# A change to a kernel

A Trainium2 kernel in raw Bass. Each change is traced through the code before it is run; then its result is given, and at the end why.

## The inputs

The reference program's inputs, by name, type and shape:

~~~text
r_input_ids: int32 [2048, 50]
r_input_mask: int32 [2048, 50]
L0_rec_emb_table: float32 [12501, 128]
L0_rec_gru_kernel: float32 [128, 384]
L0_rec_gru_rec_kernel: float32 [128, 384]
L0_rec_gru_bias: float32 [2, 384]
~~~

## The kernel

This version passes the check below.

~~~python
from contextlib import ExitStack
from dataclasses import dataclass
import concourse.bass as bass
from concourse import mybir
F32 = mybir.dt.float32
F32R = mybir.dt.float32r
I32 = mybir.dt.int32
U32 = mybir.dt.uint32
ALU = mybir.AluOpType
ACT = mybir.ActivationFunctionType
AX = mybir.AxisListType
P = 128
LANE = 512
HALF = LANE // 2
LANES = 4
CHUNK = 512
BANK = 512
BIG = 1.0e30
HUGE = 3.0e38
COPIES = 128
@dataclass
class Block:
    lane: int
    c0: int
    width: int
    t: int
    prev: int
    slots: list
    uses: list
    freed: int
    split: bool = False
    parts: int = 0
    vocab: int = -1
    front: range = range(0)
    behind: range = range(0)
    early: bool = False
@dataclass
class Pair:
    tile: int
    v0: int
    width: int
    parts: int
def schedule(T):
    a, b = [(lane, 0, HALF) for lane in range(LANES)], [(lane, HALF, HALF) for lane in range(LANES)]
    order = [a[0], a[1], b[0], b[1]] * T
    second = len(order)
    order += [a[2], b[2], a[3], a[2], b[2], b[3]] * (T // 2)
    third = len(order)
    order += [a[3], b[3]] * (T - T // 2)
    def units(g):
        if g < second:
            return 0, 0, False
        return 1, int(g >= third or (g - second) % 3 == 2), False
    return order, second, units, [range(0, 4), range(4, 6), range(6, 8)]
def plan(T, chunks):
    order, split_from, units, groups = schedule(T)
    RING = 8
    taken = [0] * (2 * LANES)
    latest = [-1] * (2 * LANES)
    filled, user = [0] * RING, [-1] * RING
    blocks, place = [], 0
    for g, (lane, c0, width) in enumerate(order):
        halves = range(2 * lane + c0 // HALF, 2 * lane + (c0 + width) // HALF)
        t = taken[halves[0]]
        assert all(taken[h] == t for h in halves)
        slots = [(place + i) % RING for i in range(len(halves))]
        place += len(halves)
        freed = max(user[s] for s in slots)
        for s in slots:
            filled[s] += 1
            user[s] = g
        blocks.append(Block(lane, c0, width, t, max(latest[h] for h in halves), slots, [filled[s] for s in slots], freed))
        blocks[g].split = g >= split_from and t > 0
        for h in halves:
            taken[h] += 1
            latest[h] = g
    assert all(n == T for n in taken)
    follower, parts = [None] * (2 * LANES), 0
    wanted = [False] * len(blocks)
    for g in reversed(range(len(blocks))):
        b = blocks[g]
        for h in range(2 * b.lane + b.c0 // HALF, 2 * b.lane + (b.c0 + b.width) // HALF):
            if follower[h] is None or blocks[follower[h]].split:
                wanted[g] = True
            follower[h] = g
    for g, b in enumerate(blocks):
        if wanted[g]:
            parts += 1
            b.parts = parts
    for i in range(len(chunks)):
        blocks[4 * i].vocab = i
    unit = 0
    for g, b in enumerate(blocks):
        front, behind, b.early = units(g)
        b.front, b.behind = range(unit, unit + front), range(unit + front, unit + front + behind)
        unit += front + behind
    assert unit % 2 == 0
    pairs = []
    for group in groups:
        for i, (v0, width) in enumerate(chunks):
            for h in group:
                parts = blocks[latest[h]].parts if i == 0 else 0
                for b in blocks:
                    if 2 * len(pairs) in (*b.front, *b.behind):
                        assert blocks.index(b) > max(latest[h], 4 * len(chunks) - 4)
                pairs.append(Pair(2 * h, v0, width, parts))
    assert len(pairs) == 2 * LANES * len(chunks)
    return blocks, pairs, unit // 2
def gru_logits(nc, ids, mask, emb, w_in, w_rec, bias, out):
    B, T = ids.shape
    V, H = emb.shape
    G = 3 * H
    NT = B // P
    TPL = LANE // P
    SETS = 2
    FULL = V // CHUNK
    REST = V - FULL * CHUNK
    TPC = CHUNK // P
    VP = V + V % 2
    SLOTS = 4
    STORES = 4
    PUTS = 4
    UPP = 2
    WHOLE = [(j, P) for j in range(TPC)]
    RAGGED = [(j, min(P, REST - j * P)) for j in range((REST + P - 1) // P)]
    CHUNKS = [(FULL * CHUNK, REST)] + [(c * CHUNK, CHUNK) for c in range(FULL)]
    FREEZE = V + COPIES
    assert H == P and B == LANES * LANE and len(RAGGED) == 2
    blocks, pairs, BESIDE = plan(T, CHUNKS)
    table = nc.dram_tensor("gate_table", [FREEZE + 1, G], F32).ap()
    out_v = out.rearrange("(p n) v -> p n v", n=NT)
    with ExitStack() as ctx:
        def sb(name, shape, dt=F32):
            return ctx.enter_context(nc.sbuf_tensor(name, shape, dt))
        def psum(name, shape):
            return ctx.enter_context(nc.psum_tensor(name, shape, F32))
        def sem(name):
            return ctx.enter_context(nc.semaphore(name))
        ident = sb("ident", [P, P], F32R)
        w_in_sb = sb("w_in_sb", [P, G])
        w_in_hi = sb("w_in_hi", [P, G], F32R)
        w_in_lo = sb("w_in_lo", [P, G], F32R)
        w_rec_sb = sb("w_rec_sb", [P, G])
        w_rec_hi = sb("w_rec_hi", [P, G], F32R)
        w_rec_lo = sb("w_rec_lo", [P, G], F32R)
        bias_sb = sb("bias_sb", [P, 2, 3])
        zr_bias = sb("zr_bias", [P, 2])
        warm = sb("warm", [P, SETS])
        nan_row = sb("nan_row", [P, NT])
        index = sb("index", [P, NT, T], U32)
        gathered = sb("gathered", [P, STORES, TPC, G], F32R)
        state = sb("state", [P, LANES, LANE])
        state_hi = sb("state_hi", [P, LANES, LANE], F32R)
        state_lo = sb("state_lo", [P, LANES, LANE], F32R)
        table_rows = sb("table_rows", [P, STORES, TPC, G])
        emb_rows = sb("emb_rows", [P, SLOTS, TPC, H])
        embT_hi = sb("embT_hi", [P, VP], F32R)
        embT_lo = sb("embT_lo", [P, VP], F32R)
        logits = sb("logits", [P, PUTS * UPP, CHUNK])
        length = sb("length", [P, NT])
        last = sb("last", [P, NT])
        wrap = sb("wrap", [P, NT])
        bad = sb("bad", [P, NT])
        copy_int = sb("copy_int", [P, 1], I32)
        copy_f = sb("copy_f", [P, 1])
        steps_sb = table_rows[:].rearrange("p k n g -> p (k n g)")[:, 0:3 * SETS * LANE].rearrange("p (a b c) -> p a b c", a=3, b=SETS)
        r_sb, cand, kept = steps_sb[:, 0], steps_sb[:, 1], steps_sb[:, 2]
        rowsT_hi = state_hi[:, 2:4]
        rowsT_lo = state_lo[:, 2:4]
        freeze_row = state[0:1, 2, 0:G]
        scratch = logits[:].rearrange("p n v -> p (n v)")
        ids_sb = scratch[:, 0:NT * T].bitcast(I32)
        mask_sb = scratch[:, NT * T:2 * NT * T].bitcast(I32)
        row_f = scratch[:, 2 * NT * T:3 * NT * T]
        flag_f = scratch[:, 3 * NT * T:4 * NT * T]
        t_int = scratch[:, 4 * NT * T:(4 * NT + 1) * T].bitcast(I32)
        t_f32 = scratch[:, (4 * NT + 1) * T:(4 * NT + 2) * T]
        z_ps = psum("z_ps", [P, SETS, BANK])
        r_ps = psum("r_ps", [P, SETS, BANK])
        c_ps = psum("c_ps", [P, SETS, BANK])
        x_ps = psum("x_ps", [P, 2, CHUNK])
        s_ids = sem("s_ids")
        s_w_in = sem("s_w_in")
        s_small = sem("s_small")
        s_zeroed = sem("s_zeroed")
        s_ident = sem("s_ident")
        s_iota = sem("s_iota")
        s_bias = sem("s_bias")
        s_w_in_parts = sem("s_w_in_parts")
        s_w_rec_parts = sem("s_w_rec_parts")
        s_math = sem("s_math")
        s_freeze_row = sem("s_freeze_row")
        s_freeze_out = sem("s_freeze_out")
        s_copies = sem("s_copies")
        s_emb = [sem(f"s_emb{s}") for s in range(SLOTS)]
        s_rowsT_ps = sem("s_rowsT_ps")
        s_rowsT_hi = sem("s_rowsT_hi")
        s_rowsT_lo = sem("s_rowsT_lo")
        s_proj = sem("s_proj")
        s_proj_dve = sem("s_proj_dve")
        s_proj_act = sem("s_proj_act")
        s_table = [sem(f"s_table{k}") for k in range(STORES)]
        s_gather = [sem(f"s_gather{s}") for s in range(2 * STORES)]
        s_turned = sem("s_turned")
        s_rec = sem("s_rec")
        s_z_in = sem("s_z_in")
        s_r = sem("s_r")
        s_z = sem("s_z")
        s_scaled = sem("s_scaled")
        s_cand = sem("s_cand")
        s_kept = sem("s_kept")
        s_new = sem("s_new")
        s_start = sem("s_start")
        s_state = sem("s_state")
        s_state_hi = sem("s_state_hi")
        s_state_lo = sem("s_state_lo")
        s_rows = sem("s_rows")
        s_rowsT = sem("s_rowsT")
        s_hi = sem("s_hi")
        s_lo = sem("s_lo")
        s_unit = sem("s_unit")
        s_copied = [sem(f"s_copied{j}") for j in range(UPP)]
        s_out = [sem(f"s_out{p}") for p in range(PUTS)]
        def tiles_at(i):
            return RAGGED if i == 0 else WHOLE
        def width_at(i):
            return CHUNKS[i][1]
        def rows_at(rows, i):
            return rows[bass.ds(CHUNKS[i][0], CHUNK), :].rearrange("(p n) h -> p n h", n=TPC)
        def ragged_rows(j, m):
            return slice(FULL * CHUNK + j * P, FULL * CHUNK + j * P + m)
        def tiles_made(i):
            before = 0 if i == 0 else len(RAGGED) + TPC * (i - 1)
            return before, before // 2
        def stores_of(k, i):
            return len(range(k, i, STORES)) + (len(RAGGED) - 1 if k == 0 and i > 0 else 0)
        def tile_rows(slot, n):
            return gathered[:, slot // 2, 2 * (slot % 2) + n]
        def tiles_of(b):
            first = b.lane * TPL + b.c0 // P
            return [(n, b.slots[n // 2], n % 2, first + n) for n in range(b.width // P)]
        def chunk_rows(i):
            return emb[bass.ds(CHUNKS[i][0], CHUNK), :].rearrange("(n p) h -> p n h", p=P)
        block = ctx.enter_context(nc.Block())
        @block.sync
        def _(sp):
            sp.dma_start(w_in_sb[:], w_in).then_inc(s_w_in, 16)
            def load_rows(i):
                s = i % SLOTS
                if i == 0:
                    for j, m in RAGGED:
                        sp.dma_start(emb_rows[0:m, 0, j, :], emb[ragged_rows(j, m), :]).then_inc(s_emb[0], 16)
                else:
                    sp.dma_start(emb_rows[:, s], rows_at(emb, i)).then_inc(s_emb[s], 16)
            def store_rows(i):
                k = i % STORES
                sp.wait_ge(s_proj_dve, tiles_made(i + 1)[1])
                sp.wait_ge(s_proj_act, tiles_made(i + 1)[1])
                if i > 0:
                    sp.dma_start(rows_at(table, i), table_rows[:, k]).then_inc(s_table[k], 16)
                    return
                for j, m in RAGGED:
                    sp.dma_start(table[ragged_rows(j, m), :], table_rows[0:m, 0, j, :]).then_inc(s_table[0], 16)
                j, m = RAGGED[-1]
                last_row = table_rows[m - 1:m, 0, j, :].rearrange("p (a g) -> p a g", a=1)
                sp.dma_start(table[V:V + COPIES, :].rearrange("(a n) g -> a n g", a=1),
                             last_row.to_broadcast([1, COPIES, G])).then_inc(s_copies, 16)
            for i in range(SLOTS):
                load_rows(i)
            sp.dma_start(ids_sb, ids.rearrange("(p n) t -> p (n t)", n=NT)).then_inc(s_ids, 16)
            sp.dma_start(mask_sb, mask.rearrange("(p n) t -> p (n t)", n=NT)).then_inc(s_ids, 16)
            sp.dma_start(w_rec_sb[:], w_rec).then_inc(s_small, 16)
            with nc.allow_non_contiguous_dma(reason="768 words of bias, once"):
                for k in range(2):
                    sp.dma_start(bias_sb[:, k, :], bias[k].rearrange("(g p) -> p g", p=P)).then_inc(s_small, 16)
            sp.wait_ge(s_freeze_row, 2)
            sp.dma_start(table[FREEZE:FREEZE + 1, :], freeze_row).then_inc(s_freeze_out, 16)
            for i in range(len(CHUNKS)):
                if i + SLOTS < len(CHUNKS):
                    sp.wait_ge(s_rowsT_ps, i + 1)
                    load_rows(i + SLOTS)
                store_rows(i)
            sp.wait_ge(s_rowsT_ps, len(CHUNKS))
            for j, m in RAGGED:
                sp.dma_start(emb_rows[0:m, 0, j, :], emb[ragged_rows(j, m), :]).then_inc(s_rows, 16)
            for i in range(1, len(CHUNKS)):
                sp.wait_ge(s_rowsT, i)
                sp.dma_start(emb_rows[:, 0], chunk_rows(i)).then_inc(s_rows, 16)
            for u, pair in enumerate(pairs):
                p = u % PUTS
                for j in range(UPP):
                    sp.wait_ge(s_copied[j], u + 1)
                sp.dma_start(out_v[:, pair.tile:pair.tile + UPP, bass.ds(pair.v0, pair.width)],
                             logits[:, p * UPP:(p + 1) * UPP, 0:pair.width]).then_inc(s_out[p], 16)
            for p in range(PUTS):
                sp.wait_ge(s_out[p], 16 * len(range(p, len(pairs), PUTS)))
        @block.gpsimd
        def _(pool):
            nc.gpsimd.memset(ident[:].bitcast(F32), 0.0).then_inc(s_zeroed, 1)
            nc.gpsimd.iota(t_int, pattern=[[1, T]], base=0, channel_multiplier=0).then_inc(s_iota, 1)
            nc.gpsimd.iota(copy_int[:], pattern=[[0, 1]], base=1, channel_multiplier=1).then_inc(s_iota, 1)
            pool.wait_ge(s_zeroed, 1)
            nc.gpsimd.affine_select(out=ident[:], in_=ident[:].bitcast(F32), compare_op=ALU.not_equal, fill=1.0, base=0,
                                    pattern=[[-1, P]], channel_multiplier=1).then_inc(s_ident, 1)
            if VP > V:
                nc.gpsimd.memset(embT_hi[:, V:VP].bitcast(F32), 0.0)
                nc.gpsimd.memset(embT_lo[:, V:VP].bitcast(F32), 0.0)
            for lane in range(2):
                nc.gpsimd.memset(state[:, lane], 0.0).then_inc(s_start, 1)
            for k in range(STORES):
                pool.wait_ge(s_table[k], 16 * stores_of(k, len(CHUNKS)))
            pool.wait_ge(s_freeze_out, 16)
            pool.wait_ge(s_copies, 16)
            pool.wait_ge(s_math, MATH_STEPS)
            for b in blocks:
                if b.freed >= 0:
                    pool.wait_ge(s_turned, b.freed + 1)
                for _, slot, n, tile in tiles_of(b):
                    nc.gpsimd.indirect_dma_start(
                        tile_rows(slot, n).bitcast(F32), None, table,
                        bass.IndirectOffsetOnAxis(ap=index[:, tile, b.t:b.t + 1], axis=0)).then_inc(s_gather[slot], 16)
        @block.tensor
        def _(pe):
            pe.wait_ge(s_ident, 1)
            def turn_rows(bank, slot, tiles):
                for j, m in tiles:
                    turned = nc.tensor.transpose(x_ps[:, bank, j * P:j * P + m], emb_rows[0:m, slot, j, :],
                                                 ident[0:m, 0:m].bitcast(F32))
                return turned
            def transpose_rows(i):
                pe.wait_ge(s_emb[i % SLOTS], 16 * (len(range(i % SLOTS, i + 1, SLOTS)) + (i % SLOTS == 0) * (len(RAGGED) - 1)))
                if i >= 2:
                    pe.wait_ge(s_rowsT_lo, i - 1)
                turn_rows(i % 2, i % SLOTS, tiles_at(i)).then_inc(s_rowsT_ps, 1)
            def project(i):
                pe.wait_ge(s_rowsT_lo, i + 1)
                for j, m in tiles_at(i):
                    if i > 0 and j < len(tiles_at(i - 1)):
                        pe.wait_ge((s_proj_dve, s_proj_act)[j % 2], tiles_made(i - 1)[1] + j // 2 + 1)
                    bank = (z_ps, r_ps)[j // 2][0:m, j % 2, 0:G]
                    high = rowsT_hi[:, i % 2, j * P:j * P + m]
                    low = rowsT_lo[:, i % 2, j * P:j * P + m]
                    nc.tensor.matmul(bank, high, w_in_hi[:], start=True, stop=False)
                    nc.tensor.matmul(bank, high, w_in_lo[:], start=False, stop=False)
                    nc.tensor.matmul(bank, low, w_in_hi[:], start=False, stop=True).then_inc(s_proj, 1)
            transpose_rows(0)
            transpose_rows(1)
            pe.wait_ge(s_w_in_parts, 2)
            for i in range(len(CHUNKS)):
                project(i)
                if i + 2 < len(CHUNKS):
                    transpose_rows(i + 2)
            pe.wait_ge(s_small, 16 * 3)
            pe.wait_ge(s_w_rec_parts, 2)
            pe.wait_ge(s_proj_dve, tiles_made(len(CHUNKS))[1])
            pe.wait_ge(s_proj_act, tiles_made(len(CHUNKS))[1])
            def add_rows(bank, b, gate, first):
                for n, slot, k, _ in tiles_of(b):
                    turned = nc.tensor.matmul(bank[:, n * P:(n + 1) * P].bitcast(F32R),
                                              tile_rows(slot, k)[:, gate * H:(gate + 1) * H],
                                              ident[:], is_transpose=True, start=(first and n == 0), stop=True,
                                              skip_group_check=True)
                return turned
            def add_state(bank, h, gate, first):
                return nc.tensor.matmul(bank, w_rec_sb[:, gate * H:(gate + 1) * H], h, start=first, stop=True,
                                        skip_group_check=True)
            def add_high(bank, high, gate, first):
                cols = slice(gate * H, (gate + 1) * H)
                nc.tensor.matmul(bank, w_rec_hi[:, cols], high, start=first, stop=True, skip_group_check=True)
                return nc.tensor.matmul(bank, w_rec_lo[:, cols], high, start=False, stop=True, skip_group_check=True)
            def add_low(bank, low, gate):
                return nc.tensor.matmul(bank, w_rec_hi[:, gate * H:(gate + 1) * H], low, start=False, stop=True,
                                        skip_group_check=True)
            def vocabulary(i):
                pe.wait_ge(s_rows, 16 * (len(RAGGED) + i))
                if i > 0:
                    pe.wait_ge(s_lo, i)
                turn_rows(0, 0, tiles_at(i)).then_inc(s_rowsT, 1)
            def unit(pair, j, bank):
                even = pair.width + pair.width % 2
                lane, n = (pair.tile + j) // TPL, (pair.tile + j) % TPL
                high = state_hi[:, lane, n * P:(n + 1) * P]
                low = state_lo[:, lane, n * P:(n + 1) * P]
                nc.tensor.matmul(bank[:, 0:even], high, embT_hi[:, bass.ds(pair.v0, even)], start=True, stop=False)
                nc.tensor.matmul(bank[:, 0:even], high, embT_lo[:, bass.ds(pair.v0, even)], start=False, stop=False)
                nc.tensor.matmul(bank[:, 0:even], low, embT_hi[:, bass.ds(pair.v0, even)],
                                 start=False, stop=True).then_inc(s_unit, 1)
            def unit_beside(w):
                u, j = w // UPP, w % UPP
                pair = pairs[u]
                if u == 0:
                    pe.wait_ge(s_lo, len(CHUNKS))
                else:
                    pe.wait_ge(s_copied[j], u)
                if pair.parts and j == 0:
                    pe.wait_ge(s_state_lo, pair.parts)
                unit(pair, j, x_ps[:, j])
            def step(g, b):
                h, high, low = (s[:, b.lane, b.c0:b.c0 + b.width] for s in (state, state_hi, state_lo))
                z_bank, r_bank, c_bank = (t[:, g % SETS, 0:b.width] for t in (z_ps, r_ps, c_ps))
                for slot, use in zip(b.slots, b.uses):
                    pe.wait_ge(s_gather[slot], 16 * 2 * use)
                pe.wait_ge(s_z, g + 1)
                add_rows(r_bank, b, 1, True)
                if b.t == 0:
                    pe.wait_ge(s_start, 2 if b.lane < 2 else 4)
                if g >= SETS:
                    pe.wait_ge(s_state, max(b.prev, g - SETS) + 1)
                if not b.split:
                    add_state(r_bank, h, 1, False).then_inc(s_rec, 1)
                    add_state(c_bank, h, 2, True).then_inc(s_rec, 1)
                    add_rows(z_bank, b, 0, True)
                    add_state(z_bank, h, 0, False).then_inc(s_z_in, 1)
                else:
                    pe.wait_ge(s_state_hi, blocks[b.prev].parts)
                    add_high(r_bank, high, 1, False)
                    add_high(c_bank, high, 2, True)
                    pe.wait_ge(s_state_lo, blocks[b.prev].parts)
                    add_low(r_bank, low, 1).then_inc(s_rec, 1)
                    add_low(c_bank, low, 2).then_inc(s_rec, 1)
                    add_rows(z_bank, b, 0, True)
                    add_high(z_bank, high, 0, False)
                    add_low(z_bank, low, 0).then_inc(s_z_in, 1)
                if b.vocab >= 0:
                    vocabulary(b.vocab)
                for w in b.front:
                    unit_beside(w)
                pe.wait_ge(s_scaled, g + 1)
                add_rows(c_bank, b, 2, False).then_inc(s_turned, 1)
                for w in b.behind:
                    unit_beside(w)
            for g, b in enumerate(blocks):
                step(g, b)
            for u in range(BESIDE, len(pairs)):
                i, pair = u - BESIDE, pairs[u]
                for j in range(UPP):
                    if i != 1:
                        pe.wait_ge(s_copied[j], u if i == 0 else u - 1)
                    if i == 1 and j == 0:
                        pe.wait_ge(s_state, len(blocks))
                    if pair.parts and j == 0:
                        pe.wait_ge(s_state_lo, pair.parts)
                    unit(pair, j, (x_ps, z_ps)[i % 2][:, j])
        @block.scalar
        def _(act):
            def table_high(i):
                act.wait_ge(s_rowsT_ps, i + 1)
                if i >= 2:
                    act.wait_ge(s_proj, tiles_made(i - 1)[0])
                nc.scalar.copy(rowsT_hi[:, i % 2, 0:width_at(i)], x_ps[:, i % 2, 0:width_at(i)]).then_inc(s_rowsT_hi, 1)
            def table_tiles(i):
                for j, m in tiles_at(i)[1::2]:
                    act.wait_ge(s_proj, tiles_made(i)[0] + j + 1)
                    if i >= STORES and j == 1:
                        act.wait_ge(s_table[i % STORES], 16 * stores_of(i % STORES, i))
                        if i == STORES:
                            act.wait_ge(s_copies, 16)
                    nc.scalar.copy(table_rows[0:m, i % STORES, j, :], (z_ps, r_ps)[j // 2][0:m, 1, 0:G]).then_inc(s_proj_act, 1)
            table_high(0)
            for i in range(len(CHUNKS)):
                if i + 1 < len(CHUNKS):
                    table_high(i + 1)
                table_tiles(i)
            act.wait_ge(s_bias, 1)
            for b in range(SETS):
                nc.scalar.activation(warm[:, b:b + 1], zr_bias[:, b:b + 1], ACT.Sigmoid).then_inc(s_z, 1)
            def high_part(i):
                v0, width = CHUNKS[i]
                act.wait_ge(s_rowsT, i + 1)
                nc.scalar.copy(embT_hi[:, bass.ds(v0, width)], x_ps[:, 0, 0:width]).then_inc(s_hi, 1)
            def copy_unit(u, j, bank):
                pair, p = pairs[u], u % PUTS
                act.wait_ge(s_unit, UPP * u + j + 1)
                if u >= PUTS:
                    act.wait_ge(s_out[p], 16 * (u // PUTS))
                nc.scalar.activation(logits[:, p * UPP + j, 0:pair.width], bank[:, 0:pair.width], ACT.Identity,
                                     bias=nan_row[:, pair.tile + j:pair.tile + j + 1]).then_inc(s_copied[j], 1)
            def gate(g, b):
                r, new = r_sb[:, g % SETS, 0:b.width], cand[:, g % SETS, 0:b.width]
                r_bank, z_bank, c_bank = (t[:, g % SETS, 0:b.width] for t in (r_ps, z_ps, c_ps))
                act.wait_ge(s_rec, 2 * g + 1)
                nc.scalar.activation(r, r_bank, ACT.Sigmoid, bias=zr_bias[:, 1:2]).then_inc(s_r, 1)
                act.wait_ge(s_z_in, g + 1)
                nc.scalar.activation(z_bank, z_bank, ACT.Sigmoid, bias=zr_bias[:, 0:1]).then_inc(s_z, 1)
                if b.vocab >= 0:
                    high_part(b.vocab)
                if b.early:
                    for w in b.front:
                        copy_unit(w // UPP, w % UPP, x_ps[:, w % UPP])
                act.wait_ge(s_turned, g + 1)
                nc.scalar.activation(new, c_bank, ACT.Tanh, bias=bias_sb[:, 0, 2:3]).then_inc(s_cand, 1)
                for w in (*(() if b.early else b.front), *b.behind):
                    copy_unit(w // UPP, w % UPP, x_ps[:, w % UPP])
            for g, b in enumerate(blocks):
                gate(g, b)
            for u in range(BESIDE, len(pairs)):
                copy_unit(u, 0, (x_ps, z_ps)[(u - BESIDE) % 2][:, 0])
        @block.vector
        def _(dve):
            nc.vector.memset(freeze_row[:, 0:H], BIG).then_inc(s_freeze_row, 1)
            nc.vector.memset(freeze_row[:, H:G], 0.0).then_inc(s_freeze_row, 1)
            def split(high, low, whole, s_parts):
                nc.vector.tensor_copy(high, whole).then_inc(s_parts, 1)
                dve.wait_ge(s_parts, 1)
                nc.vector.tensor_tensor(low, whole, high.bitcast(F32), ALU.subtract).then_inc(s_parts, 1)
            dve.wait_ge(s_w_in, 16)
            split(w_in_hi[:], w_in_lo[:], w_in_sb[:], s_w_in_parts)
            def table_low(i):
                dve.wait_ge(s_rowsT_hi, i + 1)
                k, width = i % 2, width_at(i)
                nc.vector.tensor_tensor(rowsT_lo[:, k, 0:width], x_ps[:, k, 0:width], rowsT_hi[:, k, 0:width].bitcast(F32),
                                        ALU.subtract).then_inc(s_rowsT_lo, 1)
            def table_tiles(i):
                for j, m in tiles_at(i)[0::2]:
                    dve.wait_ge(s_proj, tiles_made(i)[0] + j + 1)
                    if i >= STORES and j == 0:
                        dve.wait_ge(s_table[i % STORES], 16 * stores_of(i % STORES, i))
                        if i == STORES:
                            dve.wait_ge(s_copies, 16)
                    nc.vector.tensor_copy(table_rows[0:m, i % STORES, j, :], (z_ps, r_ps)[j // 2][0:m, 0, 0:G]).then_inc(s_proj_dve, 1)
            def weights():
                dve.wait_ge(s_small, 16 * 3)
                nc.vector.tensor_tensor(zr_bias[:], bias_sb[:, 0, 0:2], bias_sb[:, 1, 0:2], ALU.add).then_inc(s_bias, 1)
                split(w_rec_hi[:], w_rec_lo[:], w_rec_sb[:], s_w_rec_parts)
            steps = [0]
            def chained(ins):
                steps[0] += 1
                ins.then_inc(s_math, 1)
                dve.wait_ge(s_math, steps[0])
            def last_positions():
                dve.wait_ge(s_ids, 32)
                dve.wait_ge(s_iota, 2)
                chained(nc.vector.tensor_copy(copy_f[:], copy_int[:]))
                chained(nc.vector.tensor_reduce(length[:], mask_sb.rearrange("p (n t) -> p n t", t=T), AX.X, ALU.add))
                chained(nc.vector.tensor_scalar(length[:], length[:], -1.0, None, ALU.add))
                chained(nc.vector.tensor_scalar(wrap[:], length[:], 0.0, float(T), ALU.is_lt, ALU.mult))
                chained(nc.vector.tensor_tensor(last[:], length[:], wrap[:], ALU.add))
            def nan_rows():
                chained(nc.vector.tensor_scalar(bad[:], last[:], 0.0, None, ALU.is_lt))
                chained(nc.vector.tensor_scalar(wrap[:], last[:], float(T - 1), None, ALU.is_gt))
                chained(nc.vector.tensor_tensor(bad[:], bad[:], wrap[:], ALU.add))
                chained(nc.vector.tensor_scalar(bad[:], bad[:], HUGE, HUGE, ALU.mult, ALU.mult))
                chained(nc.vector.tensor_tensor(nan_row[:], bad[:], bad[:], ALU.subtract))
            def token_rows():
                chained(nc.vector.tensor_copy(row_f, ids_sb))
                chained(nc.vector.tensor_scalar(flag_f, row_f, 0.0, float(V), ALU.is_lt, ALU.mult))
                chained(nc.vector.tensor_tensor(row_f, row_f, flag_f, ALU.add))
                chained(nc.vector.tensor_scalar(flag_f, row_f, float(V - 1), copy_f[:, 0:1], ALU.is_gt, ALU.mult))
                chained(nc.vector.tensor_scalar(row_f, row_f, 0.0, float(V - 1), ALU.max, ALU.min))
                chained(nc.vector.tensor_tensor(row_f, row_f, flag_f, ALU.add))
            def behind_last():
                chained(nc.vector.tensor_copy(t_f32, t_int))
                chained(nc.vector.tensor_tensor(flag_f.rearrange("p (n t) -> p n t", t=T),
                                        t_f32.rearrange("p (a t) -> p a t", a=1).to_broadcast([P, NT, T]),
                                        last[:].rearrange("p (n a) -> p n a", a=1).to_broadcast([P, NT, T]), ALU.is_gt))
                chained(nc.vector.scalar_tensor_tensor(out=index[:].rearrange("p n t -> p (n t)"), in0=flag_f,
                                                       scalar=float(FREEZE), in1=row_f, op0=ALU.mult, op1=ALU.max))
            between = {1: weights, 2: last_positions, 3: nan_rows, 5: token_rows, 7: behind_last}
            table_low(0)
            for i in range(len(CHUNKS)):
                if i + 1 < len(CHUNKS):
                    table_low(i + 1)
                table_tiles(i)
                if i in between:
                    between[i]()
            assert steps[0] == MATH_STEPS
            def state_parts(g, b):
                h, high, low = (s[:, b.lane, b.c0:b.c0 + b.width] for s in (state, state_hi, state_lo))
                dve.wait_ge(s_state, g + 1)
                nc.vector.tensor_copy(high, h).then_inc(s_state_hi, 1)
                dve.wait_ge(s_state_hi, b.parts)
                nc.vector.tensor_tensor(low, h, high.bitcast(F32), ALU.subtract).then_inc(s_state_lo, 1)
            def low_part(i):
                v0, width = CHUNKS[i]
                dve.wait_ge(s_hi, i + 1)
                nc.vector.tensor_tensor(embT_lo[:, bass.ds(v0, width)], x_ps[:, 0, 0:width],
                                        embT_hi[:, bass.ds(v0, width)].bitcast(F32), ALU.subtract).then_inc(s_lo, 1)
            def update(g, b):
                h = state[:, b.lane, b.c0:b.c0 + b.width]
                z, r, new, kept_b, c_bank = (t[:, g % SETS, 0:b.width] for t in (z_ps, r_sb, cand, kept, c_ps))
                dve.wait_ge(s_rec, 2 * g + 2)
                dve.wait_ge(s_r, g + 1)
                nc.vector.scalar_tensor_tensor(out=c_bank, in0=c_bank, scalar=bias_sb[:, 1, 2:3], in1=r,
                                               op0=ALU.add, op1=ALU.mult).then_inc(s_scaled, 1)
                if g > 0 and blocks[g - 1].parts:
                    state_parts(g - 1, blocks[g - 1])
                dve.wait_ge(s_z, g + 1 + SETS)
                nc.vector.tensor_tensor(kept_b, z, h, ALU.mult).then_inc(s_kept, 1)
                if b.vocab >= 0:
                    low_part(b.vocab)
                dve.wait_ge(s_cand, g + 1)
                nc.vector.scalar_tensor_tensor(out=c_bank, in0=z, scalar=-1.0, in1=new, op0=ALU.add, op1=ALU.mult).then_inc(s_new, 1)
                dve.wait_ge(s_kept, g + 1)
                dve.wait_ge(s_new, g + 1)
                nc.vector.tensor_tensor(h, kept_b, c_bank, ALU.subtract).then_inc(s_state, 1)
            for g, b in enumerate(blocks):
                update(g, b)
                if g == 3:
                    for lane in range(2, 4):
                        nc.vector.memset(state[:, lane], 0.0).then_inc(s_start, 1)
            state_parts(len(blocks) - 1, blocks[-1])
            for u in range(BESIDE, len(pairs)):
                pair, p = pairs[u], u % PUTS
                dve.wait_ge(s_unit, UPP * u + 2)
                if u >= PUTS:
                    dve.wait_ge(s_out[p], 16 * (u // PUTS))
                nc.vector.tensor_scalar(logits[:, p * UPP + 1, 0:pair.width], (x_ps, z_ps)[(u - BESIDE) % 2][:, 1, 0:pair.width],
                                        nan_row[:, pair.tile + 1:pair.tile + 2], None, ALU.add).then_inc(s_copied[1], 1)
MATH_STEPS = 5 + 5 + 6 + 3
_INS = ['r_input_ids', 'r_input_mask', 'L0_rec_emb_table', 'L0_rec_gru_kernel', 'L0_rec_gru_rec_kernel',
        'L0_rec_gru_bias']
def kernel(**inputs):
    import numpy as _np
    import concourse.bacc as _bacc
    from concourse import mybir as _mybir
    from concourse.bass_utils import run_bass_kernel_spmd as _run
    nc = _bacc.Bacc("TRN2", target_bir_lowering=False, num_devices=1)
    arrays, args = {}, []
    for name in _INS:
        a = _np.ascontiguousarray(inputs[name])
        arrays[f"in_{name}_dram"] = a
        args.append(nc.dram_tensor(f"in_{name}_dram", a.shape, _mybir.dt.from_np(a.dtype), kind="ExternalInput").ap())
    shape = (inputs['r_input_ids'].shape[0], inputs['L0_rec_emb_table'].shape[0])
    args.append(nc.dram_tensor("out_0_dram", shape, F32, kind="ExternalOutput").ap())
    gru_logits(nc, *args)
    r = _run(nc, [arrays], core_ids=[0])
    return r.results[0]["out_0_dram"]
~~~

## The check

Each version is built for the chip and then run in the instruction-level simulator with its race detector on. The run must end, and the outputs must be finite and agree with the reference within bounds. A version can fail by a data race, a semaphore race, a deadlock, NaN or inf, wrong values, a read of memory that it has not written, or a refusal by the build. The simulator fills memory that was never written with NaN and refuses most reads of bytes that still belong to an earlier tile.

## Change 1, to the kernel above

~~~diff
--- before.py
+++ after.py
@@ -33,7 +33,7 @@
     vocab: int = -1
     front: range = range(0)
     behind: range = range(0)
-    early: bool = False
+    skewed: bool = False
 @dataclass
 class Pair:
     tile: int
@@ -49,11 +49,11 @@
     order += [a[3], b[3]] * (T - T // 2)
     def units(g):
         if g < second:
-            return 0, 0, False
-        return 1, int(g >= third or (g - second) % 3 == 2), False
-    return order, second, units, [range(0, 4), range(4, 6), range(6, 8)]
+            return 0, 0
+        return (1, 1) if g >= third else (1 + int((g - second) % 3 == 2), 0)
+    return order, second, third, units, [range(0, 4), range(4, 6), range(6, 8)]
 def plan(T, chunks):
-    order, split_from, units, groups = schedule(T)
+    order, split_from, skewed, units, groups = schedule(T)
     RING = 8
     taken = [0] * (2 * LANES)
     latest = [-1] * (2 * LANES)
@@ -91,7 +91,8 @@
         blocks[4 * i].vocab = i
     unit = 0
     for g, b in enumerate(blocks):
-        front, behind, b.early = units(g)
+        b.skewed = g < skewed
+        front, behind = units(g)
         b.front, b.behind = range(unit, unit + front), range(unit + front, unit + front + behind)
         unit += front + behind
     assert unit % 2 == 0
@@ -113,6 +114,7 @@
     NT = B // P
     TPL = LANE // P
     SETS = 2
+    CSETS = 3
     FULL = V // CHUNK
     REST = V - FULL * CHUNK
     TPC = CHUNK // P
@@ -176,8 +178,8 @@
         t_int = scratch[:, 4 * NT * T:(4 * NT + 1) * T].bitcast(I32)
         t_f32 = scratch[:, (4 * NT + 1) * T:(4 * NT + 2) * T]
         z_ps = psum("z_ps", [P, SETS, BANK])
-        r_ps = psum("r_ps", [P, SETS, BANK])
-        c_ps = psum("c_ps", [P, SETS, BANK])
+        r_ps = psum("r_ps", [P, BANK])
+        c_ps = psum("c_ps", [P, CSETS, BANK])
         x_ps = psum("x_ps", [P, 2, CHUNK])
         s_ids = sem("s_ids")
         s_w_in = sem("s_w_in")
@@ -221,6 +223,7 @@
         s_unit = sem("s_unit")
         s_copied = [sem(f"s_copied{j}") for j in range(UPP)]
         s_out = [sem(f"s_out{p}") for p in range(PUTS)]
+        table_banks = (z_ps[:, 0], z_ps[:, 1], r_ps[:], c_ps[:, 0])
         def tiles_at(i):
             return RAGGED if i == 0 else WHOLE
         def width_at(i):
@@ -337,7 +340,7 @@
                 for j, m in tiles_at(i):
                     if i > 0 and j < len(tiles_at(i - 1)):
                         pe.wait_ge((s_proj_dve, s_proj_act)[j % 2], tiles_made(i - 1)[1] + j // 2 + 1)
-                    bank = (z_ps, r_ps)[j // 2][0:m, j % 2, 0:G]
+                    bank = table_banks[j][0:m, 0:G]
                     high = rowsT_hi[:, i % 2, j * P:j * P + m]
                     low = rowsT_lo[:, i % 2, j * P:j * P + m]
                     nc.tensor.matmul(bank, high, w_in_hi[:], start=True, stop=False)
@@ -395,22 +398,23 @@
                 if pair.parts and j == 0:
                     pe.wait_ge(s_state_lo, pair.parts)
                 unit(pair, j, x_ps[:, j])
-            def step(g, b):
-                h, high, low = (s[:, b.lane, b.c0:b.c0 + b.width] for s in (state, state_hi, state_lo))
-                z_bank, r_bank, c_bank = (t[:, g % SETS, 0:b.width] for t in (z_ps, r_ps, c_ps))
+            def parts_of(b):
+                return (s[:, b.lane, b.c0:b.c0 + b.width] for s in (state, state_hi, state_lo))
+            def products(g, b):
+                h, high, low = parts_of(b)
+                r_bank, c_bank = r_ps[:, 0:b.width], c_ps[:, g % CSETS, 0:b.width]
                 for slot, use in zip(b.slots, b.uses):
                     pe.wait_ge(s_gather[slot], 16 * 2 * use)
-                pe.wait_ge(s_z, g + 1)
+                if g > 0:
+                    pe.wait_ge(s_r, g)
                 add_rows(r_bank, b, 1, True)
                 if b.t == 0:
                     pe.wait_ge(s_start, 2 if b.lane < 2 else 4)
-                if g >= SETS:
-                    pe.wait_ge(s_state, max(b.prev, g - SETS) + 1)
+                if g >= CSETS:
+                    pe.wait_ge(s_state, max(b.prev, g - CSETS) + 1)
                 if not b.split:
                     add_state(r_bank, h, 1, False).then_inc(s_rec, 1)
                     add_state(c_bank, h, 2, True).then_inc(s_rec, 1)
-                    add_rows(z_bank, b, 0, True)
-                    add_state(z_bank, h, 0, False).then_inc(s_z_in, 1)
                 else:
                     pe.wait_ge(s_state_hi, blocks[b.prev].parts)
                     add_high(r_bank, high, 1, False)
@@ -418,19 +422,37 @@
                     pe.wait_ge(s_state_lo, blocks[b.prev].parts)
                     add_low(r_bank, low, 1).then_inc(s_rec, 1)
                     add_low(c_bank, low, 2).then_inc(s_rec, 1)
-                    add_rows(z_bank, b, 0, True)
+            def update_gate(g, b):
+                h, high, low = parts_of(b)
+                z_bank = z_ps[:, g % SETS, 0:b.width]
+                if g >= SETS:
+                    pe.wait_ge(s_new, g - SETS + 1)
+                add_rows(z_bank, b, 0, True)
+                if not b.split:
+                    add_state(z_bank, h, 0, False).then_inc(s_z_in, 1)
+                else:
                     add_high(z_bank, high, 0, False)
                     add_low(z_bank, low, 0).then_inc(s_z_in, 1)
+            def beside(b):
                 if b.vocab >= 0:
                     vocabulary(b.vocab)
                 for w in b.front:
                     unit_beside(w)
+            def candidate_rows(g, b):
                 pe.wait_ge(s_scaled, g + 1)
-                add_rows(c_bank, b, 2, False).then_inc(s_turned, 1)
+                add_rows(c_ps[:, g % CSETS, 0:b.width], b, 2, False).then_inc(s_turned, 1)
                 for w in b.behind:
                     unit_beside(w)
             for g, b in enumerate(blocks):
-                step(g, b)
+                products(g, b)
+                if b.skewed:
+                    beside(b)
+                if g > 0 and blocks[g - 1].skewed:
+                    candidate_rows(g - 1, blocks[g - 1])
+                update_gate(g, b)
+                if not b.skewed:
+                    beside(b)
+                    candidate_rows(g, b)
             for u in range(BESIDE, len(pairs)):
                 i, pair = u - BESIDE, pairs[u]
                 for j in range(UPP):
@@ -455,7 +477,7 @@
                         act.wait_ge(s_table[i % STORES], 16 * stores_of(i % STORES, i))
                         if i == STORES:
                             act.wait_ge(s_copies, 16)
-                    nc.scalar.copy(table_rows[0:m, i % STORES, j, :], (z_ps, r_ps)[j // 2][0:m, 1, 0:G]).then_inc(s_proj_act, 1)
+                    nc.scalar.copy(table_rows[0:m, i % STORES, j, :], table_banks[j][0:m, 0:G]).then_inc(s_proj_act, 1)
             table_high(0)
             for i in range(len(CHUNKS)):
                 if i + 1 < len(CHUNKS):
@@ -475,24 +497,27 @@
                     act.wait_ge(s_out[p], 16 * (u // PUTS))
                 nc.scalar.activation(logits[:, p * UPP + j, 0:pair.width], bank[:, 0:pair.width], ACT.Identity,
                                      bias=nan_row[:, pair.tile + j:pair.tile + j + 1]).then_inc(s_copied[j], 1)
-            def gate(g, b):
-                r, new = r_sb[:, g % SETS, 0:b.width], cand[:, g % SETS, 0:b.width]
-                r_bank, z_bank, c_bank = (t[:, g % SETS, 0:b.width] for t in (r_ps, z_ps, c_ps))
+            def reset_gate(g, b):
                 act.wait_ge(s_rec, 2 * g + 1)
-                nc.scalar.activation(r, r_bank, ACT.Sigmoid, bias=zr_bias[:, 1:2]).then_inc(s_r, 1)
+                nc.scalar.activation(r_sb[:, g % SETS, 0:b.width], r_ps[:, 0:b.width], ACT.Sigmoid, bias=zr_bias[:, 1:2]).then_inc(s_r, 1)
+            def update_gate(g, b):
+                z_bank = z_ps[:, g % SETS, 0:b.width]
                 act.wait_ge(s_z_in, g + 1)
                 nc.scalar.activation(z_bank, z_bank, ACT.Sigmoid, bias=zr_bias[:, 0:1]).then_inc(s_z, 1)
                 if b.vocab >= 0:
                     high_part(b.vocab)
-                if b.early:
-                    for w in b.front:
-                        copy_unit(w // UPP, w % UPP, x_ps[:, w % UPP])
+            def candidate(g, b):
                 act.wait_ge(s_turned, g + 1)
-                nc.scalar.activation(new, c_bank, ACT.Tanh, bias=bias_sb[:, 0, 2:3]).then_inc(s_cand, 1)
-                for w in (*(() if b.early else b.front), *b.behind):
+                nc.scalar.activation(cand[:, g % SETS, 0:b.width], c_ps[:, g % CSETS, 0:b.width], ACT.Tanh, bias=bias_sb[:, 0, 2:3]).then_inc(s_cand, 1)
+            for g, b in enumerate(blocks):
+                reset_gate(g, b)
+                if g > 0 and blocks[g - 1].skewed:
+                    candidate(g - 1, blocks[g - 1])
+                update_gate(g, b)
+                if not b.skewed:
+                    candidate(g, b)
+                for w in (*b.front, *b.behind):
                     copy_unit(w // UPP, w % UPP, x_ps[:, w % UPP])
-            for g, b in enumerate(blocks):
-                gate(g, b)
             for u in range(BESIDE, len(pairs)):
                 copy_unit(u, 0, (x_ps, z_ps)[(u - BESIDE) % 2][:, 0])
         @block.vector
@@ -517,7 +542,7 @@
                         dve.wait_ge(s_table[i % STORES], 16 * stores_of(i % STORES, i))
                         if i == STORES:
                             dve.wait_ge(s_copies, 16)
-                    nc.vector.tensor_copy(table_rows[0:m, i % STORES, j, :], (z_ps, r_ps)[j // 2][0:m, 0, 0:G]).then_inc(s_proj_dve, 1)
+                    nc.vector.tensor_copy(table_rows[0:m, i % STORES, j, :], table_banks[j][0:m, 0:G]).then_inc(s_proj_dve, 1)
             def weights():
                 dve.wait_ge(s_small, 16 * 3)
                 nc.vector.tensor_tensor(zr_bias[:], bias_sb[:, 0, 0:2], bias_sb[:, 1, 0:2], ALU.add).then_inc(s_bias, 1)
@@ -575,26 +600,38 @@
                 dve.wait_ge(s_hi, i + 1)
                 nc.vector.tensor_tensor(embT_lo[:, bass.ds(v0, width)], x_ps[:, 0, 0:width],
                                         embT_hi[:, bass.ds(v0, width)].bitcast(F32), ALU.subtract).then_inc(s_lo, 1)
-            def update(g, b):
-                h = state[:, b.lane, b.c0:b.c0 + b.width]
-                z, r, new, kept_b, c_bank = (t[:, g % SETS, 0:b.width] for t in (z_ps, r_sb, cand, kept, c_ps))
+            def scaled(g, b):
+                c_bank = c_ps[:, g % CSETS, 0:b.width]
                 dve.wait_ge(s_rec, 2 * g + 2)
                 dve.wait_ge(s_r, g + 1)
-                nc.vector.scalar_tensor_tensor(out=c_bank, in0=c_bank, scalar=bias_sb[:, 1, 2:3], in1=r,
+                nc.vector.scalar_tensor_tensor(out=c_bank, in0=c_bank, scalar=bias_sb[:, 1, 2:3], in1=r_sb[:, g % SETS, 0:b.width],
                                                op0=ALU.add, op1=ALU.mult).then_inc(s_scaled, 1)
-                if g > 0 and blocks[g - 1].parts:
-                    state_parts(g - 1, blocks[g - 1])
+            def keep(g, b):
                 dve.wait_ge(s_z, g + 1 + SETS)
-                nc.vector.tensor_tensor(kept_b, z, h, ALU.mult).then_inc(s_kept, 1)
-                if b.vocab >= 0:
-                    low_part(b.vocab)
+                nc.vector.tensor_tensor(kept[:, g % SETS, 0:b.width], z_ps[:, g % SETS, 0:b.width],
+                                        state[:, b.lane, b.c0:b.c0 + b.width], ALU.mult).then_inc(s_kept, 1)
+            def new_state(g, b):
+                h = state[:, b.lane, b.c0:b.c0 + b.width]
+                z, new, kept_b, c_bank = z_ps[:, g % SETS, 0:b.width], cand[:, g % SETS, 0:b.width], kept[:, g % SETS, 0:b.width], c_ps[:, g % CSETS, 0:b.width]
                 dve.wait_ge(s_cand, g + 1)
                 nc.vector.scalar_tensor_tensor(out=c_bank, in0=z, scalar=-1.0, in1=new, op0=ALU.add, op1=ALU.mult).then_inc(s_new, 1)
                 dve.wait_ge(s_kept, g + 1)
                 dve.wait_ge(s_new, g + 1)
                 nc.vector.tensor_tensor(h, kept_b, c_bank, ALU.subtract).then_inc(s_state, 1)
             for g, b in enumerate(blocks):
-                update(g, b)
+                before = blocks[g - 1] if g > 0 else None
+                if before and before.skewed:
+                    keep(g - 1, before)
+                scaled(g, b)
+                if before and before.skewed:
+                    new_state(g - 1, before)
+                if before and before.parts:
+                    state_parts(g - 1, before)
+                if b.vocab >= 0:
+                    low_part(b.vocab)
+                if not b.skewed:
+                    keep(g, b)
+                    new_state(g, b)
                 if g == 3:
                     for lane in range(2, 4):
                         nc.vector.memset(state[:, lane], 0.0).then_inc(s_start, 1)
~~~

### Trace

1. Diff hunks in order.
   - `Block.early` becomes `skewed`. `schedule` also returns `third`, and the units become (1 or 2, 0) before `third` and (1, 1) from it.
   - `plan` sets `b.skewed = g < skewed`.
   - `CSETS = 3`; `r_ps` drops to one bank and `c_ps` grows to three.
   - `table_banks` names z0, z1, r, c0 for the table tiles on PE, ACT and DVE.
   - PE `step` splits into `products`, `update_gate`, `beside` and `candidate_rows`; the `s_z` wait becomes `s_r`, plus a new `s_new` wait.
   - ACT `gate` splits into `reset_gate`, `update_gate` and `candidate`.
   - DVE `update` splits into `scaled`, `keep` and `new_state`.

2. Shapes and unpacking. PSUM holds z 2 + r 1 + c 3 + x 2 = 8 banks, exactly the 8 of 2 KiB. `schedule` returns five values and five are unpacked; `units` returns pairs. `table_banks[j][0:m, 0:G]` is 384 words inside one bank. DVE takes j = 0, 2 and ACT j = 1, 3, in distinct banks, and `project` still waits on the matching `s_proj_*` counter. Before the blocks PE waits for every table copy, so all banks are free at g = 0.

3. Can r's single bank be overwritten while read? `products(g)` does `pe.wait_ge(s_r, g)`, so sigmoid g-1 has completed. At g = 0 the table waits cover it. ACT reads only after `s_rec` 2g+1, attached to the last r matmul. Closed.

4. z bank g%2. `update_gate(g)` waits `s_new >= g-1`, so the multiply-add of g-2 is complete. `keep(g-2)` also reads z and has no direct wait on PE. It stands earlier on the DVE queue than that multiply-add; the Trainium skill's PSUM page calls the VectorE queue strict FIFO. The read is over.

5. c bank g%3. `products(g)` waits `s_state >= max(prev, g-3)+1`, so the final subtract of g-3, the bank's last reader, is done. At g = 3 that is `s_state >= 1`. In between, `candidate_rows(g-1)` adds to bank (g-1)%3 while `scaled(g)` works in g%3. Does a `start=True` clear bits that the late rows need? The skill's PSUM page limits the clear to one bank; `products(g)` starts only r and c[g%3], and DVE writes leave the bits alone. The accumulation survives.

6. Two-set SBUF buffers against a skew of one.
   - `r_sb`: `reset_gate(g)` overwrites g-2. ACT has already run `candidate(g-2)`, behind `s_turned`, behind PE's wait on `s_scaled >= g-1`. The read is done.
   - `cand`: skewed `candidate(g)` follows `reset_gate(g+1)`, whose products waited `s_state >= g-1`, so block g-2 is finished. At g = `third` the wait is only `third-2`, but `update_gate(third)` on PE waited `s_new >= third-1`. Closed through `s_turned`.
   - `kept`: `keep(g)` follows `new_state(g-1)`, which waited `s_new >= g`; that op is later in DVE order than the subtract of g-2, so the read is over.

7. State. PE reads h in `products(g-1)` and `update_gate(g-1)`, both before `candidate_rows(g-1)`, hence before `s_turned >= g`, `s_cand >= g` and the write of h. `keep(g)` reads h after `s_z`, which descends from `s_z_in` and PE's `s_state` wait on `prev`. `state_parts(g-1)` now follows `new_state(g-1)`, so its `s_state >= g` can be met; it overwrites high and low after PE's reads of block g-1. Both are ordered.

8. Does a dependency distance beat the skew? First phase a0,a1,b0,b1: prev = g-4. Second phase: a2 at offsets 0, 3, 6 gives distance 3, b2 the same, a3 and b3 6. `products(g)` needs state and parts of g-3, made in DVE iteration g-2 after `scaled(g-2)`; PE products g-2 and candidate rows g-3 are already issued. Boundary: a3 at `third` has prev `third-4`; b3 at `third+1` has prev `third-1`, whose state and parts are made in DVE iteration `third` before `keep(third)`. Later blocks have prev g-2, finished by unskewed iteration g-2, with parts in iteration g-1 after `scaled(g-1)`. No cycle. The last block is unskewed, so nothing remains undone.

9. `beside(g)` now stands before `candidate_rows(g-1)`: can a unit wait on parts of g-1? With C chunks, group one has 8C units, and 8(T//2) units precede `third`. The first four pairs take units 0, 2, 4, 6, placed at second, second+2, second+3, second+5, with latest second-4, second-2, second-3, second-1. At g = second the wait is for parts of second-4, long made. Group two starts at unit 8C. The unchanged assertion wants its block beyond `third-3`. Units per block are as before (1, 1, 2, then 2 each), so the passing plan implies C >= T//2, and group two starts at `third` or later, where the unskewed order runs `candidate_rows(third-1)` first. Group three's assertion stays satisfied. No deadlock.

10. Copies. Unit w waits for the copy of unit w-2. No block has more than two units, so that copy is at the end of ACT iteration g-1 or earlier, which needs only PE `update_gate(g-1)` and earlier rows. The last copies feed the tail as before: its first pair waits `s_copied[j] >= u`, and the second waits `s_state >= len(blocks)` before writing z.

11. Vocabulary at block 4i. PE transposes, ACT `high_part` follows z sigmoid g, DVE `low_part` follows `new_state(g-1)`. The next chunk waits `s_lo >= i`, met four blocks earlier. PE reaches z(g) after candidate rows g-1, whose `s_scaled >= g` comes from iteration g-1. No loop of waits.

12. `s_start`: could PE's wait for 2 be met by DVE's memsets? They follow `scaled(3)`, which waited `s_rec >= 8`, issued after PE passed the `s_start` wait of block 3. Lanes 2 and 3 wait for 4, so every increment is needed. Closed.

13. Gather ring. Slot reuse waits `s_turned >= freed+1`. PE reads r, z and c rows of g in that order, with c rows carrying `s_turned`; the skill states that matmuls complete in program order. The ring is eight blocks deep against a delay of one.

14. Forecast. No fault was found. The riskiest new access is the PE overwrite of z two blocks on, since `keep` is covered only through a later DVE instruction; `pe.wait_ge(s_new, g - SETS + 1)` with in-order DVE closes it. The other risk was the units placed ahead of the delayed candidate rows, closed by the placement traced in step 9. The version should pass.

Verdict before the run: it passes the check (chance of passing: 87 in 100).

### Result

The version passed the check.

## Why change 1 passed

A near version failed with a data race:

~~~text
PsumBankConflict: PSUM bank conflict (core 0): Activation READ(x_ps) and the earlier PE WRITE(x_ps) both use PSUM bank 7, partitions 0-31, and nothing orders them: the earlier instruction is PE instruction #2340 and engine Activation is only synchronized with PE instructions through #2335.
Prior Instruction I-7243 :  PE Matmult out=[dt.float32@x_ps_set+512:[[1024, 128], [1, 214]]] in=[dt.float32r@embT_hi_set+12288:[[12502, 128], [1, 214]], dt.float32r@state_lo_set+384:[[2048, 128], [1, 128]]] start_tensor_calc=False stop_tensor_calc=True tile_size=(128, 128) tile_position=(0, 0)  update:S[s_unit]++1
[cut]
~~~

From that version to this one:

~~~diff
--- before.py
+++ after.py
@@ -51,5 +51,5 @@
         if g < second:
             return 0, 0
-        return 1, int(g >= third or (g - second) % 3 == 2)
+        return (1, 1) if g >= third else (1 + int((g - second) % 3 == 2), 0)
     return order, second, third, units, [range(0, 4), range(4, 6), range(6, 8)]
 def plan(T, chunks):
~~~

The easiest place to break was the pairing of `unit(...)` with `copy_unit`. The ACT wait `act.wait_ge(s_unit, UPP * u + j + 1)` is a bare count. It means unit w only if PE issues the units in index order.

With the skew, PE runs `beside(b)` for block g before `candidate_rows(g - 1, ...)`, and that function issues the `behind` units of g-1. The near version gave skewed blocks a `behind` unit. Counting from `second`, its PE order is w0, w1, w2, w4, w3. ACT's wait for w3 is `s_unit` >= 4, which w4's increment meets.

The message fits. The unfinished write is `x_ps` bank 7, width 214, `state_lo_set+384`, which is lane 0, tile 3, so w3. PE is known only through #2335. Two transposes and w3's three matmuls then end at #2340, so #2335 is likely w4's last matmul.

Here `(1, 1) if g >= third else (1 + int((g - second) % 3 == 2), 0)` leaves skewed blocks no `behind` unit. From `third` on, `beside` and `candidate_rows` of one block run together. PE order is therefore index order everywhere. The rule comes from the code; the message confirms the race.

The trace in hindsight. The forecast was right, but no step checked what decided it: whether each `s_unit` count names the right unit. Step 9 lists the unit placement and tests it only for deadlock. Step 10 follows `s_copied` and never pairs `s_unit` with PE issue order. Step 14 names the z overwrite and, for deadlock, the units placed ahead of the delayed candidate rows as the risks, and neither is the near version's fault.

Step 10 is false in "needs only PE `update_gate(g-1)` and earlier rows". For an unskewed g-1, ACT also runs `candidate(g-1)` first, which waits `s_turned` >= g from `candidate_rows(g-1)`. PE issues those before `beside(g)`, so the finding stands.

The pass settles the doubts about deadlock, bank and buffer reuse under the check, not on a chip.

To carry over. When a software skew moves part of a block's work behind the next block's, list the producer's real issue order and compare it with the order assumed by every consumer that waits on a plain count, here `s_unit`.
